# A change to a kernel

A Trainium2 kernel in raw Bass. Each change is traced through the code before it is run; then its result is given, and at the end why.

## The inputs

From the reference program:

~~~python
kernel_name = 'mk_adaln_d1_jaxref_r8_675754'
_drawn_inputs = setup_inputs
def setup_inputs(seed: int=0):
    np.random.seed(seed)
    _w = jnp.asarray
    def _L0_attn_setup():
        import jax, jax.numpy as jnp
        import numpy as np
        B, S, H_DIM = (2, 256, 256)
        N_HEADS, D_HEAD = (16, 128)
        key = jax.random.key(seed)
        k1, k2, k3 = jax.random.split(key, 3)
        x = jax.random.normal(k1, (B, S, H_DIM), dtype=jnp.float32)
        w_qkv = jax.random.normal(k2, (H_DIM, 3 * N_HEADS * D_HEAD), dtype=jnp.float32) * 0.02
        w_o = jax.random.normal(k3, (N_HEADS * D_HEAD, H_DIM), dtype=jnp.float32) * 0.02
        return {'x': x, 'w_qkv': w_qkv, 'w_o': w_o}
    _L0_attn_in = _L0_attn_setup()
    def _L0_ffn_setup():
        import jax, jax.numpy as jnp
        import numpy as np
        DIM = 256
        HID = 704
        ZERO_POINT = 128.0
        def _qlinear(x, wq, scale):
            W = (wq.astype(jnp.float32) - ZERO_POINT) * scale[:, None]
            return jnp.einsum('bsd,hd->bsh', x, W)
        key = jax.random.key(seed)
        ks = jax.random.split(key, 7)
        B, S = (4, 256)
        sg = jax.random.uniform(ks[1], (HID,)) * (0.02 / np.sqrt(DIM)) + 0.0001
        su = jax.random.uniform(ks[3], (HID,)) * (0.02 / np.sqrt(DIM)) + 0.0001
        sd = jax.random.uniform(ks[5], (DIM,)) * (0.02 / np.sqrt(HID)) + 0.0001
        return {'x': jax.random.normal(ks[0], (B, S, DIM), dtype=jnp.float32), 'wq_gate': jax.random.randint(ks[2], (HID, DIM), 0, 32, dtype=jnp.int32), 's_gate': sg, 'wq_up': jax.random.randint(ks[4], (HID, DIM), 0, 32, dtype=jnp.int32), 's_up': su, 'wq_down': jax.random.randint(ks[6], (DIM, HID), 0, 32, dtype=jnp.int32), 's_down': sd}
    _L0_ffn_in = _L0_ffn_setup()
    _L0_c = _w((lambda *s: np.random.randn(*s).astype(np.float32) * 0.05)(2, 256))
    _L0_wmod = _w((lambda *s: np.random.randn(*s).astype(np.float32) * 0.05)(256, 6 * 256) * 256 ** (-0.5))
    _d = {'L0_attn_x': _L0_attn_in['x'], 'L0_attn_w_qkv': _L0_attn_in['w_qkv'], 'L0_attn_w_o': _L0_attn_in['w_o'], 'L0_ffn_wq_gate': _L0_ffn_in['wq_gate'], 'L0_ffn_s_gate': _L0_ffn_in['s_gate'], 'L0_ffn_wq_up': _L0_ffn_in['wq_up'], 'L0_ffn_s_up': _L0_ffn_in['s_up'], 'L0_ffn_wq_down': _L0_ffn_in['wq_down'], 'L0_ffn_s_down': _L0_ffn_in['s_down'], 'L0_c': _L0_c, 'L0_wmod': _L0_wmod}
    _x0 = _d['L0_attn_x']
    _d['L0_attn_x'] = jax.random.normal(jax.random.fold_in(jax.random.key(seed), 1), (2, 1024, 256), dtype=_x0.dtype)
    del _x0
    return _d
def setup_inputs(seed=0):
    import zlib
    import numpy as np
    out = dict(_drawn_inputs(seed))
    spreads = {}
    factors = {'L0_ffn_s_gate': 8.0, 'L0_ffn_s_up': 8.0, 'L0_ffn_s_down': 8.0}
    for name, (base, spread) in spreads.items():
        noise = np.random.default_rng([zlib.crc32(name.encode()), seed]).standard_normal(out[name].shape)
        drawn = base * np.exp(spread * noise) if base else spread * noise
        out[name] = jnp.asarray(drawn.astype(out[name].dtype))
    for name, factor in factors.items():
        out[name] = (out[name] * factor).astype(out[name].dtype)
    return out
~~~

## The kernel

This version passes the check below. Parts that the changes do not touch are left out, as marked.

~~~python
from contextlib import ExitStack
import concourse.bass as bass
from concourse import mybir
F32 = mybir.dt.float32
F32R = mybir.dt.float32r
I32 = mybir.dt.int32
ALU = mybir.AluOpType
ACT = mybir.ActivationFunctionType
AX = mybir.AxisListType
P = 128
BANK = 512
EPS = 1e-5
ZERO_POINT = 128.0
GATE_MIN = 0.25
def adaln_block(nc, x_d, w_qkv_d, w_o_d, wq_gate_d, s_gate_d, wq_up_d, s_up_d, wq_down_d, s_down_d,
                c_d, wmod_d, out_d):
    B, S, D = x_d.shape
    DH = 128
    NH = w_o_d.shape[0] // DH
    HID = wq_gate_d.shape[0]
    SCALE = float(DH) ** -0.5
    DC = D // P
    QT = S // P
    NT = B * QT
    PAIRS = NH // 2
    UNITS = 2 * B
    STEPS = UNITS * QT
    HF = HID // P
    HR = HID - HF * P
    HK = HF + 1
    GU = 2 * HF + 1
    TB = BANK // P
# ... lines 33 to 71 stand in the diff
            return ctx.enter_context(nc.sbuf_tensor(name, shape, dt))
        def pb(name, shape):
            return ctx.enter_context(nc.psum_tensor(name, shape, F32))
        def sem(name):
            return ctx.enter_context(nc.semaphore(name))
# ... lines 77 to 81 left out
        prob = sb("prob", [P, 4, S])
        psumw = sb("psumw", [P, 2, S])
        praw = sb("praw", [P, 2, BANK])
        ysc = sb("ysc", [P, 2, 2 * D])
        wraw = sb("wraw", [P, 3, DC, 2 * DH])
# ... lines 87 to 91 left out
        wvTh = sb("wvTh", [P, 2, DC, P], F32R)
        wvTl = sb("wvTl", [P, 2, DC, P], F32R)
        mvoh = sb("mvoh", [P, DC, 2 * D], F32R)
        mvol = sb("mvol", [P, DC, 2 * D], F32R)
        wguh = sb("wguh", [P, DC, GU * P], F32R)
# ... lines 97 to 100 left out
        ident = sb("ident", [P, P])
        ones = sb("ones", [P, 2])
        gates = sb("gates", [P, 2, B, D])
# ... lines 104 to 111 left out
        rstd = sb("rstd", [P, NT])
        nmax = sb("nmax", [P, 4])
        zsum = sb("zsum", [P, 4])
# ... lines 115 to 128 stand in the diff
        acth = qk[:, 0, 0:3, :].rearrange("p a n -> p (a n)").rearrange("p (k n) -> p k n", k=HK)
        actl = qk[:, 1, 0:3, :].rearrange("p a n -> p (a n)").rearrange("p (k n) -> p k n", k=HK)
        ffnraw = ysc[:, :, :]
        silg = prob[:, 0, :].rearrange("p (a n) -> p a n", a=2)
        act32 = prob[:, 1, :].rearrange("p (a n) -> p a n", a=2)
        score = [pb(f"score{i}", [P, 2, BANK]) for i in range(2)]
        proj = pb("proj", [P, BANK])
        misc = pb("misc", [P, BANK])
# ... lines 137 to 143 stand in the diff
        wmod_in = [sem(f"wmod_in{m}") for m in range(2)] + [sem("wmodg_in")]
        wqkv_in, wo_in = sem("wqkv_in"), sem("wo_in")
        stored = sem("stored")
# ... lines 147 to 152 stand in the diff
        proj_mm, proj_read, proj_hi, first_lo, proj_lo = (sem(n) for n in (
# ... lines 154 to 188 stand in the diff
                return P, n * P, wguh[:, c, s * P:(s + n) * P], wgul[:, c, s * P:(s + n) * P]
            _, k, n, rows = bank
            return (rows, n * D, wdh[0:rows, k:k + n, :].rearrange("p k d -> p (k d)"),
                    wdl[0:rows, k:k + n, :].rearrange("p k d -> p (k d)"))
# ... lines 193 to 198 left out
        def _(sp):
# ... lines 200 to 225 left out
            for n, (w_d, s_d) in enumerate(((wq_gate_d, s_gate_d), (wq_up_d, s_up_d))):
# ... lines 227 to 230 left out
                with nc.allow_non_contiguous_dma(reason="one scale per row"):
                    sp.dma_start(sgu[:, n * HF:(n + 1) * HF],
                                 s_d[0:HF * P].rearrange("(k p) -> p k", p=P)).then_inc(ffnw_in, 16)
                    sp.dma_start(sgu[rem, 2 * HF:GU],
                                 s_d[HF * P:HID].rearrange("(p a) -> p a", a=1)).then_inc(ffnw_in, 16)
# ... lines 236 to 245 stand in the diff
                load_wo(p + 1)
            with sp.Fori(0, PAIRS - 1) as p:
                next_pair(p)
            for t in range(NT):
                sp.wait_ge(out_done, t + 1)
# ... lines 251 to 253 left out
        def _(pool):
# ... lines 255 to 274 left out
            def y_add(n, i, b):
                t = b * QT + i
                pool.wait_ge(y_scaled, n + 1)
                if i == 0:
                    pool.wait_ge(attn_zero, 1)
                for a in range(2):
                    if a:
                        pool.wait_ge(y_added, n * 2 + 1)
# ... lines 283 to 288 stand in the diff
                pool.wait_ge(pool_chain, 2 + t + 1)
                nc.gpsimd.tensor_tensor(x[:, t, :], x[:, t, :], attn[:, t, :], ALU.add).then_inc(resid_done, 1)
            def rstd_block(m, n):
                tiles = slice(n * TB, (n + 1) * TB)
                pool.wait_ge(stats_done, m * NB + n + 1)
                nc.gpsimd.tensor_tensor(rstd[:, tiles], mv[:, tiles, 1], minus_half[:, :], ALU.pow)\
                  .then_inc(rstd_done, 1)
# ... lines 296 to 305 left out
            for c in range(DC):
                nc.gpsimd.tensor_scalar(wdraw[:, c, :], wd_i[:, c, :], -ZERO_POINT, sdn[:, c:c + 1],
                                        ALU.add, ALU.mult).then_inc(ffnw_f, 1)
            def pair(p, first, last):
                for t in range(STEPS):
# ... lines 311 to 318 stand in the diff
                          .then_inc(ffnw_lo, 1)
                    if t == WO_AT:
                        split_wo(p)
# ... lines 322 to 343 stand in the diff
            for n in range(NB * HK):
                k = n % HK
                rows = P if k < HF else HR
# ... lines 347 to 352 left out
        def _(act):
# ... lines 354 to 384 left out
            def hT_blocks(m, n):
                for c in range(DC):
                    hT_block(m, n, c)
# ... lines 388 to 390 left out
                hT_blocks(0, n)
            for g in range(4):
                proj_out(g, 0, g, (proj, misc)[g % 2])
# ... lines 394 to 401 stand in the diff
                for a in range(2):
                    last = nc.scalar.activation(ysc[:, i % 2, a * D:(a + 1) * D],
# ... lines 404 to 420 stand in the diff
                        if k >= 2:
                            act.wait_ge(ffnw_lo, k - 1)
                        nc.scalar.activation(raw, ybank[k % 2][0:rows, 0:cols], ACT.Copy)\
                          .then_inc(ffnw_read, 1)
                        act.wait_ge(ffnw_read, k + 1)
# ... lines 426 to 448 stand in the diff
                    if not (first and t < 4):
                        act.wait_ge(acc_done, p * STEPS + t - 3)
                    nc.scalar.activation(prob[:, t % 4, :], score[t % 2][:, :, :], ACT.Exp,
                                         bias=nmax[:, t % 4:t % 4 + 1], scale=1.0,
                                         accum_out=zsum[:, t % 4:t % 4 + 1]).then_inc(exp_done, 1)
            pair(0, True, False)
            with act.Fori(1, PAIRS - 1) as p:
# ... lines 456 to 472 stand in the diff
                rows = P if k < HF else HR
                act.wait_ge(act_done, n + 1)
# ... lines 475 to 485 left out
        def _(pe):
            def three(out, stat_hi, stat_lo, mov_hi, mov_lo, start, stop):
                nc.tensor.matmul(out, stat_hi, mov_hi, start=start, stop=False)
                nc.tensor.matmul(out, stat_hi, mov_lo, start=False, stop=False)
                return nc.tensor.matmul(out, stat_lo, mov_hi, start=False, stop=stop)
            def modulation(m):
# ... lines 492 to 494 left out
                for n, kind in enumerate((3 * m, 3 * m + 1)):
                    for c2 in range(DC):
                        at = (n * DC + c2) * B
                        for c in range(DC):
                            last = nc.tensor.matmul(misc[:, at:at + B],
# ... lines 500 to 514 stand in the diff
                if m == 1 and n >= 1:
                    pe.wait_ge(act_done, n * HK - 1)
                for c in chunks:
                    for t in range(TB):
                        last = nc.tensor.transpose(xnT_bank(m, n, c)[:, t * P:(t + 1) * P],
                                                   xn_of(m, n)[:, t, c * P:(c + 1) * P], ident[:, :])
                    last.then_inc(xnT_mm, 1)
# ... lines 522 to 561 left out
            def run_y(n, i, m, b, bank=None, after=None):
                c, part = m // 3, m % 3
                if m == 0:
                    signal, count = after or (y_scaled, n + i - 1)
                    if not isinstance(count, int) or count > 0:
                        pe.wait_ge(signal, count)
                st, mov = ((hTh, mvoh), (hTh, mvol), (hTl, mvoh))[part]
                t = b * QT + i
                last = nc.tensor.matmul((ybank[i % 2] if bank is None else bank)[:, :], st[:, c, t * P:(t + 1) * P], mov[:, c, :],
# ... lines 571 to 609 stand in the diff
                        last = nc.tensor.transpose(dst[:, i * P:(i + 1) * P],
                                                   wgu_f[:, s + i, c * P:(c + 1) * P], ident[:, :])
                else:
                    _, k0, n, rows = bank
                    for i in range(n):
                        for c in range(DC):
                            last = nc.tensor.transpose(
                                dst[0:rows, i * D + c * P:i * D + (c + 1) * P],
                                wdraw[:, c, (k0 + i) * P:(k0 + i) * P + rows], ident[:, :])
                last.then_inc(ffnw_mm, 1)
            def pair(p, first, last):
                for t in range(STEPS):
# ... lines 622 to 629 stand in the diff
                        else:
                            pe.wait_ge(proj_lo, p * (4 * UNITS) + 4 * j)
                    if not (first and t < 2):
                        pe.wait_ge(exp_done, p * STEPS + t - 1)
                    run_scores(t, j % 2, t % 2)
                    if not (last and ahead >= UNITS):
                        if ahead >= UNITS and g == half == 0:
                            pe.wait_ge(wqk_lo, p * 2 + 3 + (ahead - UNITS))
# ... lines 638 to 695 stand in the diff
            def run_down(nb):
                if nb:
                    pe.wait_ge(down_free, TB * nb)
                else:
                    pe.wait_ge(y_direct, QT - YP)
                for ks in (range(HF - 1), range(HF - 1, HK)):
                    for t in range(TB):
                        tile = slice(t * P, (t + 1) * P)
                        for k in ks:
                            rows = P if k < HF else HR
                            if t == 0:
                                pe.wait_ge(act_lo, nb * HK + k + 1)
                            last = three(down[t], acth[0:rows, k, tile], actl[0:rows, k, tile],
# ... lines 709 to 719 stand in the diff
        @block.vector
        def _(dve):
            links = [0]
            def link(ins):
                links[0] += 1
                ins.then_inc(dve_chain, 1)
                dve.wait_ge(dve_chain, links[0])
# ... lines 727 to 729 left out
            def statistics(n):
                tiles = range(n * TB, (n + 1) * TB)
                for t in tiles:
                    last = nc.vector.bn_stats(stats[:, t, :], x[:, t, :])
                link(last)
                for t in tiles:
                    last = nc.vector.bn_aggr(mv[:, t, :], stats[:, t, :])
                link(last)
                at = slice(tiles[0], tiles[-1] + 1)
                nc.vector.tensor_scalar_add(mv[:, at, 1], mv[:, at, 1], EPS).then_inc(stats_done, 1)
            def normalise(m, n):
                dve.wait_ge(rstd_done, m * NB + n + 1)
                if m and n or n == 2:
                    dve.wait_ge(xnT_mm, (m * NB + n) * DC)
                for t in range(TB):
                    tt = n * TB + t
                    nc.vector.tensor_scalar(xn_of(m, n)[:, t, :], x[:, tt, :], mv[:, tt, 0:1],
                                            rstd[:, tt:tt + 1], ALU.subtract, ALU.mult).then_inc(xn_done, 1)
# ... lines 748 to 759 left out
            def split_hTs(m, n):
                for c in range(DC):
                    split_hT(m, n, c)
            def first_split(g):
                w, cols = g // 2, slice(g % 2 * BANK, (g % 2 + 1) * BANK)
                dve.wait_ge(proj_hi, g + 1)
                nc.vector.tensor_tensor(qk[:, 0, 2 * w + 1, cols], praw[:, g % 2, :],
# ... lines 767 to 781 stand in the diff
                statistics(n)
            normalise(0, 0)
# ... lines 784 to 802 left out
            def run_acc(p, t):
# ... lines 804 to 807 left out
                else:
                    dve.wait_ge(acc_done, p * STEPS + t)
                    last = nc.vector.scalar_tensor_tensor(psumw[:, par, :], prob[:, buf, :],
                                                          rz[:, buf:buf + 1], psumw[:, par, :],
                                                          ALU.mult, ALU.add)
                last.then_inc(acc_done, 1)
# ... lines 814 to 848 stand in the diff
            with dve.Fori(1, PAIRS - 1) as p:
                pair(p, False, False)
# ... lines 851 to 854 left out
            def residual(t):
                i = t % QT
                if i < YP:
                    dve.wait_ge(y_added, (y_count(PAIRS, 0) + i + 1) * 2)
                else:
# ... lines 860 to 868 stand in the diff
                for a in range(2):
                    last = nc.vector.scalar_tensor_tensor(
                        attn[:, t, :], ylast[i][:, a * D:(a + 1) * D], colsum[:, UNITS - 2 + a, i:i + 1],
                        attn[:, t, :], ALU.mult, ALU.add)
                    if a == 0:
                        link(last)
                last.then_inc(y_direct, 1)
# ... lines 876 to 882 stand in the diff
                nc.vector.tensor_tensor(act32[0:rows, n % 2, :], up[0:rows, :], silg[0:rows, n % 2, :],
                                        ALU.mult).then_inc(act_done, 1)
            def finish(t):
                dve.wait_ge(down_mm, t + 1)
                nc.vector.tensor_tensor(attn[:, t, :], down[t % TB], gates[:, 1, t // QT, :], ALU.mult)\
                  .then_inc(down_free, 1)
# ... lines 889 to 901 stand in the diff
                for k in range(HK):
                    ffn_mult(nb * HK + k)
# ... lines 904 to 935 left out
~~~

## The check

Each version is built for the chip and then run in the instruction-level simulator with its race detector on. The run must end, and the outputs must be finite and agree with the reference within bounds. A version can fail by a data race, a semaphore race, a deadlock, NaN or inf, wrong values, a read of memory that it has not written, or a refusal by the build. The simulator fills memory that was never written with NaN and refuses most reads of bytes that still belong to an earlier tile.

## Change 1, to the kernel above

~~~diff
--- before.py
+++ after.py
@@ -33,39 +33,42 @@
     NB = NT // TB
     assert B == 2 and D == 256 and S == 1024 and NH % 2 == 0 and HR == 64
     UNIT = [(0, 0), (1, 0), (0, 1), (1, 1)]
-    CSTEP = 3
-    T_AT, M0_AT, M1_AT = 5, 12, 14
-    T_EV, M0_EV, M1_EV = 6, 13, 15
-    WO_AT, WQK_AT = 8, (2 * QT + 2, 3 * QT + 2)
+    CSTEP, CEV = 3, (4, 5)
+    T_AT, M0_AT, M1_AT = 6, 13, 14
+    T_EV, M0_EV, M1_EV = 7, 14, 15
+    WO_AT, WQK_AT = 9, (2 * QT + 1, 3 * QT + 1)
     YM = 3 * DC
-    YRANGE = [(0, M0_AT), (M1_EV, STEPS - 1)]
+    YRANGE = [(0, M0_AT - 1), (M1_EV, STEPS - 1)]
     YSUM = [CSTEP, 2 * QT + CSTEP]
-    def y_schedule(phase):
+    def y_schedule(phase, last=False):
         t0, t1 = YRANGE[phase]
-        other = {t: 8 for t in range(CSTEP, STEPS, QT)}
-        other.update({T_AT: 2, M0_AT: 6})
+        other = {t: 2 for t in range(STEPS) if t % QT in (CSTEP, CSTEP + 1) or t == T_AT}
+        if not last:
+            other.update({t: 3 + other.get(t, 0) for t in range(STEPS - QT - 1, STEPS)})
         done = {t0 - 1: 0}
         for t in range(t0, t1 + 1):
-            load = QT * YM - done[t - 1] + sum(other.get(u, 0) for u in range(t, t1 + 1))
-            n = max(0, -(-load // (t1 - t + 1)) - other.get(t, 0))
-            limit = 3 if t == M1_EV else 2 * YM if t <= YSUM[phase] + 1 else QT * YM
-            done[t] = min(done[t - 1] + n, limit) if t < t1 else QT * YM
+            goal, end = (2 * YM, YSUM[phase] + 1) if t <= YSUM[phase] + 1 else (QT * YM, t1)
+            load = goal - done[t - 1] + sum(other.get(u, 0) for u in range(t, end + 1))
+            n = max(0, -(-load // (end - t + 1)) - other.get(t, 0))
+            done[t] = min(done[t - 1] + n, 3 if t == M1_EV else goal) if t < end else goal
         return done
     YDONE = [y_schedule(phase) for phase in range(2)]
-    def y_matmuls(t):
+    YDONE_LAST = [y_schedule(phase, True) for phase in range(2)]
+    def y_matmuls(t, last=False):
         for phase, (t0, t1) in enumerate(YRANGE):
             if t0 <= t <= t1:
-                return phase, range(YDONE[phase][t - 1], YDONE[phase][t])
+                done = (YDONE_LAST if last else YDONE)[phase]
+                return phase, range(done[t - 1], done[t])
         return 0, range(0)
-    def y_scales(t):
+    def y_scales(t, last=False):
         tiles = []
         for phase in range(2):
             for i in range(QT):
-                done = min(u for u, n in YDONE[phase].items() if n >= (i + 1) * YM)
-                if t == max(done + 1, YSUM[phase]):
+                done = min(u for u, n in (YDONE_LAST if last else YDONE)[phase].items() if n >= (i + 1) * YM)
+                if t == max(done + 1, YSUM[phase] + (1 if i == 1 else 0)):
                     tiles.append((phase, i))
         return tiles
-    assert y_scales(STEPS) == [(1, QT - 1)]
+    assert y_scales(STEPS) == y_scales(STEPS, True) == [(1, QT - 1)]
     ctx = ExitStack()
     with ctx:
         def sb(name, shape, dt=F32):
@@ -115,14 +118,14 @@
         rz = sb("rz", [P, 4])
         colsum = sb("colsum", [P, UNITS, QT])
         wmod = prob[:, 0:3, :].rearrange("p a n -> p (a n)").rearrange("p (c n) -> p c n", c=DC)
+        gtmp = wraw[:, 0:2, :, :].rearrange("p w c n -> p (w c n)")
         htmp = [attn[:, NT - TB:NT, :].rearrange("p (a t) d -> p a (t d)", a=2),
-                prob[:, 3, :].rearrange("p (a n) -> p a n", a=2)]
+                gtmp.rearrange("p (a n) -> p a n", a=2)]
         xn_praw, xn_ysc = (m[:, :, :].rearrange("p a n -> p (a n)").rearrange("p (t d) -> p t d", t=TB)
                            for m in (praw, ysc))
         xn_prob = prob[:, 3, :].rearrange("p (t d) -> p t d", t=TB)
         scbc = woraw[:, :, :].rearrange("p a n -> p (a n)").rearrange("p (c b n) -> p c b n", c=DC, b=B)
         wgate = gates[:, :, :, :]
-        gtmp = psumw[:, 1, :].rearrange("p (g b d) -> p g b d", g=2, b=B)
         wgu_f = attn[:, 0:GU, :]
         wgu_i = attn[:, 0:GU, :].bitcast(I32)
         wd_i = wdraw[:, :, :].bitcast(I32)
@@ -137,7 +140,7 @@
         ybank = [pb(f"ybank{i}", [P, BANK]) for i in range(2)]
         four = [score[0][:, 0, :], score[0][:, 1, :], score[1][:, 0, :], score[1][:, 1, :]]
         YP = QT // 2
-        ylast = [ybank[0], proj, ybank[1], four[0], four[1], ybank[0], proj, ybank[1]]
+        ylast = [ybank[0], proj, four[0], four[1], ybank[1], ybank[0], proj, ybank[1]]
         down = [ybank[0][:, 0:D], ybank[1][:, 0:D], proj[:, 0:D], misc[:, 0:D]]
         x_in = [sem(f"x_in{i}") for i in range(NB)]
         c_in, ffnw_in = sem("c_in"), sem("ffnw_in")
@@ -147,6 +150,7 @@
         const_done, pool_chain, dve_chain = sem("const_done"), sem("pool_chain"), sem("dve_chain")
         siluc_done, scbc_done, mod_mm, gate_mm, gate_read, mod_done = (sem(n) for n in (
             "siluc_done", "scbc_done", "mod_mm", "gate_mm", "gate_read", "mod_done"))
+        gates_done = sem("gates_done")
         stats_done, rstd_done, xn_done = sem("stats_done"), sem("rstd_done"), sem("xn_done")
         xnT_mm, hT_hi, hT_lo = sem("xnT_mm"), sem("hT_hi"), sem("hT_lo")
         wqk_hi, wqk_lo, wo_hi, wo_lo = sem("wqk_hi"), sem("wqk_lo"), sem("wo_hi"), sem("wo_lo")
@@ -154,35 +158,42 @@
             "proj_mm", "proj_read", "proj_hi", "first_lo", "proj_lo"))
         score_mm, max_done, exp_done, rz_done, acc_done = (sem(n) for n in (
             "score_mm", "max_done", "exp_done", "rz_done", "acc_done"))
-        misc_mm, misc_hi, misc_free = sem("misc_mm"), sem("misc_hi"), sem("misc_free")
+        sums_mm, sums_done = sem("sums_mm"), sem("sums_done")
+        wvo_mm, wvo_hi, wvo_lo = sem("wvo_mm"), sem("wvo_hi"), sem("wvo_lo")
         y_mm, y_scaled, y_added, y_direct, resid_done = (sem(n) for n in (
             "y_mm", "y_scaled", "y_added", "y_direct", "resid_done"))
-        ffnw_f, ffnw_mm, ffnw_read, ffnw_hi, ffnw_lo, attn_zero = (sem(n) for n in (
-            "ffnw_f", "ffnw_mm", "ffnw_read", "ffnw_hi", "ffnw_lo", "attn_zero"))
+        ffnw_f, ffnw_mm, ffnw_read, ffnw_hi, ffnw_lo, ffnw_split, attn_zero = (sem(n) for n in (
+            "ffnw_f", "ffnw_mm", "ffnw_read", "ffnw_hi", "ffnw_lo", "ffnw_split", "attn_zero"))
         gu_mm, sil_done, act_done, act_hi, act_lo = (sem(n) for n in (
             "gu_mm", "sil_done", "act_done", "act_hi", "act_lo"))
         down_mm, down_free, out_done = sem("down_mm"), sem("down_free"), sem("out_done")
         def f32(ap):
             return ap.bitcast(F32)
+        WVO = 1 + DC
         def y_count(p, phase):
             return p * 2 * QT + (0 if phase else -QT)
-        MISC = 7
-        M_T, M_C0, M_M0, M_M1, M_C1, M_C2, M_C3 = range(MISC)
+        def sums_count(p, j, half):
+            return p * (2 * UNITS) + 2 * j + half + 1
         def xn_of(m, n):
             return (xn_praw, xn_ysc, xn_ysc, xn_prob)[n] if m == 0 else xn_praw
         def xnT_bank(m, n, c):
             if m == 0:
                 return four[n * DC + c] if n < 2 else (misc, ybank[0], ybank[1], misc)[(n - 2) * DC + c][:, :]
-            return four[c if n else DC + c]
-        def misc_n(p, what):
-            return p * MISC + what + 1
+            return four[DC + c]
         def proj_at(t):
             return (t + 1) // QT + 1, (t + 1) % QT // 2, (t + 1) % 2
         ffn_banks = [("gu", c, s, min(4, GU - s)) for c in range(DC) for s in range(0, GU, 4)]
         ffn_banks += [("dn", k, min(2, HF - k), P) for k in range(0, HF, 2)] + [("dn", HF, 1, HR)]
-        FFN_AT, GATE_AT = 4, 3
-        assert FFN_AT + len(ffn_banks) < YRANGE[1][0]
+        FFN_AT = dict(enumerate((4, 6, 8, 10, 11, 12, 14, 16, 22, 24)))
+        FFN_OF = {t: k for k, t in FFN_AT.items()}
+        FFN_Y = 2 * -(-GU // 4)
+        GATE_AT = (3, 5)
+        assert len(ffn_banks) == len(FFN_AT) and DC == 2
         HT_AT = {2: 0, 3: 1}
+        GUARD_AT = (4, 6, 8, 10)
+        STAT_AT, NORM_AT = 28, 30
+        def gu_bank(n, half):
+            return four[2 * ((n + 1) % 2) + half]
         def ffn_views(bank):
             if bank[0] == "gu":
                 _, c, s, n = bank
@@ -236,10 +247,10 @@
             sp.dma_start(wd_i, wq_down_d.rearrange("(c p) k -> p c k", p=P)).then_inc(ffnw_in, 16)
             with nc.allow_non_contiguous_dma(reason="one scale per row"):
                 sp.dma_start(sdn[:, :], s_down_d.rearrange("(c p) -> p c", p=P)).then_inc(ffnw_in, 16)
-            sp.wait_ge(gate_mm, 1)
+            sp.wait_ge(gate_mm, 2)
             load_wo(0)
             def next_pair(p):
-                sp.wait_ge(misc_mm, misc_n(p, M_T))
+                sp.wait_ge(wvo_mm, p * WVO + 1)
                 sp.wait_ge(wqk_lo, p * 2 + 2)
                 load_qkv(p + 1)
                 sp.wait_ge(wo_lo, p + 1)
@@ -283,6 +294,8 @@
                     nc.gpsimd.tensor_tensor(attn[:, t, :], attn[:, t, :], ysc[:, i % 2, a * D:(a + 1) * D],
                                             ALU.add).then_inc(y_added, 1)
             def residual(t):
+                if t == 0:
+                    pool.wait_ge(gates_done, 1)
                 pool.wait_ge(y_added, (y_count(PAIRS - 1, 1) + t + 1) * 2)
                 nc.gpsimd.tensor_tensor(attn[:, t, :], attn[:, t, :], gates[:, 0, 0, :], ALU.mult)\
                   .then_inc(pool_chain, 1)
@@ -311,8 +324,8 @@
                     ahead, g, half = proj_at(t)
                     if half and not (last and ahead >= UNITS):
                         proj_split(p * (4 * UNITS) + 4 * ahead + g, ahead % 2, g)
-                    k = t - 1 - FFN_AT
-                    if first and 0 <= k < len(ffn_banks):
+                    if first and FFN_OF.get(t - 1, FFN_Y) < FFN_Y:
+                        k = FFN_OF[t - 1]
                         rows, cols, hi, lo = ffn_views(ffn_banks[k])
                         pool.wait_ge(ffnw_hi, k + 1)
                         nc.gpsimd.tensor_tensor(lo, ffnraw[0:rows, k % 2, 0:cols], f32(hi), ALU.subtract)\
@@ -322,22 +335,23 @@
                     if t in WQK_AT and not last:
                         split_wqk(p + 1, WQK_AT.index(t))
                     if first and t == YRANGE[1][0]:
-                        pool.wait_ge(ffnw_mm, len(ffn_banks))
+                        pool.wait_ge(ffnw_mm, FFN_Y)
                         nc.gpsimd.memset(attn[:, :, :], 0.0).then_inc(attn_zero, 1)
                     if t == 0 and not first:
                         y_add(y_count(p, 0) - 1, QT - 1, 0)
-                    for phase, tile in y_scales(t):
+                    for phase, tile in y_scales(t, last):
                         if not (first and phase == 0):
                             y_add(y_count(p, phase) + tile, tile, 1 - phase)
                             if last and phase:
                                 residual(tile)
+                    if last and t == STAT_AT:
+                        rstd_block(1, 0)
             pair(0, True, False)
             with pool.Fori(1, PAIRS - 1) as p:
                 pair(p, False, False)
             pair(PAIRS - 1, False, True)
             y_add(y_count(PAIRS, 0) - 1, QT - 1, 0)
             residual(QT - 1)
-            rstd_block(1, 0)
             for i in range(YP):
                 y_add(y_count(PAIRS, 0) + i, i, 1)
             rstd_block(1, 1)
@@ -394,8 +408,8 @@
             hT_blocks(0, 2)
             def y_scale(n, i, b, sums, bank=None):
                 act.wait_ge(y_mm, n + 1)
-                if i == 0:
-                    act.wait_ge(misc_free, sums)
+                if i % (QT // 2) == 0:
+                    act.wait_ge(sums_done, sums + (i > 0))
                 if not isinstance(n, int) or n >= 2:
                     act.wait_ge(y_added, n * 2 - 2)
                 bank = ybank[i % 2] if bank is None else bank
@@ -404,17 +418,33 @@
                                                 bank[:, a * D:(a + 1) * D], ACT.Copy,
                                                 scale=colsum[:, 2 * b + a, i:i + 1])
                 last.then_inc(y_scaled, 1)
+            def sum_rows(n, unit, half):
+                act.wait_ge(sums_mm, n)
+                for i in range(QT // 2):
+                    at = half * (QT // 2) + i
+                    tile = misc[:, i * P:(i + 1) * P]
+                    last = nc.scalar.activation(tile, tile, ACT.Copy, accum_out=colsum[:, unit, at:at + 1])
+                last.then_inc(sums_done, 1)
             def pair(p, first, last):
                 for t in range(STEPS):
-                    if first and t == GATE_AT + 1:
-                        act.wait_ge(gate_mm, 1)
-                        for n in range(2):
-                            nc.scalar.activation(gtmp[:, n, :, :], ybank[n][:, :], ACT.Copy)\
+                    for half in range(2):
+                        if t % QT == CEV[half] and not (first and t < QT):
+                            j = t // QT - 1
+                            sum_rows(sums_count(p, j, half), j % UNITS, half)
+                    for n in range(2):
+                        if first and t == GATE_AT[n] + 1:
+                            act.wait_ge(gate_mm, n + 1)
+                            nc.scalar.activation(gates[:, n, :, :], ybank[n][:, :], ACT.Copy)\
                               .then_inc(gate_read, 1)
                     if first and t in HT_AT:
                         hT_block(0, NB - 1, HT_AT[t])
-                    k = t - 1 - FFN_AT
-                    if first and 0 <= k < len(ffn_banks):
+                    if first and FFN_OF.get(t - 1, 0) >= FFN_Y:
+                        k = FFN_OF[t - 1]
+                        rows, cols, hi, _ = ffn_views(ffn_banks[k])
+                        act.wait_ge(ffnw_mm, k + 1)
+                        nc.scalar.activation(hi, misc[0:rows, 0:cols], ACT.Copy).then_inc(ffnw_hi, 1)
+                    elif first and t - 1 in FFN_OF:
+                        k = FFN_OF[t - 1]
                         rows, cols, hi, _ = ffn_views(ffn_banks[k])
                         raw = ffnraw[0:rows, k % 2, 0:cols]
                         act.wait_ge(ffnw_mm, k + 1)
@@ -426,23 +456,23 @@
                         nc.scalar.activation(hi, raw, ACT.Copy).then_inc(ffnw_hi, 1)
                     if t == 0 and not first:
                         y_scale(y_count(p, 0) - 1, QT - 1, 0, None)
-                    for phase, tile in y_scales(t):
+                    for phase, tile in y_scales(t, last):
                         if not (first and phase == 0):
                             y_scale(y_count(p, phase) + tile, tile, 1 - phase,
-                                    misc_n(p, M_C1 if phase else -1))
+                                    sums_count(p, 1 if phase else -1, 0))
                     ahead, g, half = proj_at(t)
                     if half and not (last and ahead >= UNITS):
                         proj_out(p * (4 * UNITS) + 4 * ahead + g, ahead % 2, g)
                     if t == T_EV:
-                        act.wait_ge(misc_mm, misc_n(p, M_T))
-                        nc.scalar.activation(wvTh[:, :, :, :], misc[:, :], ACT.Copy).then_inc(misc_hi, 1)
+                        act.wait_ge(wvo_mm, p * WVO + 1)
+                        nc.scalar.activation(wvTh[:, :, :, :], misc[:, :], ACT.Copy).then_inc(wvo_hi, 1)
                     if t == WO_AT:
                         act.wait_ge(wo_in, p * 16 + 16)
                         nc.scalar.activation(woh[:, :, :], woraw[:, :, :], ACT.Copy).then_inc(wo_hi, 1)
-                    for c, at, what in ((0, M0_EV, M_M0), (1, M1_EV, M_M1)):
+                    for c, at in enumerate((M0_EV, M1_EV)):
                         if t == at:
-                            act.wait_ge(misc_mm, misc_n(p, what))
-                            nc.scalar.activation(mvoh[:, c, :], misc[:, :], ACT.Copy).then_inc(misc_hi, 1)
+                            act.wait_ge(wvo_mm, p * WVO + 2 + c)
+                            nc.scalar.activation(mvoh[:, c, :], ybank[c][:, :], ACT.Copy).then_inc(wvo_hi, 1)
                     if t in WQK_AT and not last:
                         split_wqk(p + 1, WQK_AT.index(t))
                     act.wait_ge(max_done, p * STEPS + t + 1)
@@ -456,17 +486,18 @@
                 pair(p, False, False)
             pair(PAIRS - 1, False, True)
             y_scale(y_count(PAIRS, 0) - 1, QT - 1, 0, None)
+            hT_blocks(1, 0)
             for i in range(YP):
-                y_scale(y_count(PAIRS, 0) + i, i, 1, misc_n(PAIRS, -1), ylast[i])
-                if i == 1:
-                    hT_blocks(1, 0)
+                if i < 2:
+                    sum_rows(sums_count(PAIRS, -1, i), UNITS - 1, i)
+                y_scale(y_count(PAIRS, 0) + i, i, 1, sums_count(PAIRS, -1, 0), ylast[i])
             def ffn_act(n):
                 k = n % HK
                 rows = P if k < HF else HR
                 act.wait_ge(gu_mm, n + 1)
                 if n >= 2:
                     act.wait_ge(act_done, n - 1)
-                nc.scalar.activation(silg[0:rows, n % 2, :], four[2 * (n % 2)][0:rows, :], ACT.Silu)\
+                nc.scalar.activation(silg[0:rows, n % 2, :], gu_bank(n, 0)[0:rows, :], ACT.Silu)\
                   .then_inc(sil_done, 1)
             def ffn_hi(n):
                 k = n % HK
@@ -500,15 +531,15 @@
                                                     wmod[:, c, kind * D + c2 * P:kind * D + (c2 + 1) * P],
                                                     siluc[:, c, :], start=c == 0, stop=c == DC - 1)
                 last.then_inc(mod_mm, 1)
-            def gate_rows():
-                pe.wait_ge(scbc_done, 1)
-                pe.wait_ge(wmod_in[2], 32)
-                for n in range(2):
-                    for b in range(B):
-                        for c in range(DC):
-                            last = nc.tensor.matmul(ybank[n][:, b * D:(b + 1) * D], scbc[:, c, b, :],
-                                                    wgate[:, n, c, :],
-                                                    start=c == 0, stop=c == DC - 1)
+            def gate_rows(n):
+                if n == 0:
+                    pe.wait_ge(scbc_done, 1)
+                    pe.wait_ge(wmod_in[2], 32)
+                    pe.wait_ge(hT_hi, 3 * DC + 1)
+                for b in range(B):
+                    for c in range(DC):
+                        last = nc.tensor.matmul(ybank[n][:, b * D:(b + 1) * D], scbc[:, c, b, :],
+                                                wgate[:, n, c, :], start=c == 0, stop=c == DC - 1)
                 last.then_inc(gate_mm, 1)
             def transpose_xn(m, n, chunks=range(DC)):
                 pe.wait_ge(xn_done, m * NT + (n + 1) * TB)
@@ -571,39 +602,54 @@
                                         start=m == 0, stop=m == YM - 1)
                 if m == YM - 1:
                     last.then_inc(y_mm, 1)
-            def run_colsum(p, par, done, what):
-                pe.wait_ge(acc_done, done)
-                wait_misc(p, what)
-                for kt in range(QT):
-                    last = nc.tensor.matmul(misc[:, kt:kt + 1], psumw[:, par, kt * P:(kt + 1) * P],
-                                            ones[:, 0:1], start=True, stop=True)
-                last.then_inc(misc_mm, 1)
-            def wait_misc(p, what):
-                if what != M_T or not isinstance(p, int) or p > 0:
-                    pe.wait_ge(misc_free, misc_n(p, what) - 1)
-            def run_wvT(p):
+            def run_sums(p, j, half, ffn=0):
+                if ffn:
+                    pe.wait_ge(ffnw_split, ffn)
+                n = sums_count(p, j, half)
+                if half == 0:
+                    pe.wait_ge(acc_done, p * STEPS + (j + 1) * QT)
+                if half == 0 and j == 0:
+                    pe.wait_ge(wvo_lo, p * WVO + 1)
+                else:
+                    pe.wait_ge(sums_done, n - 1)
+                for i in range(QT // 2):
+                    at = half * (QT // 2) + i
+                    last = nc.tensor.transpose(misc[:, i * P:(i + 1) * P],
+                                               psumw[:, j % 2, at * P:(at + 1) * P], ident[:, :])
+                last.then_inc(sums_mm, 1)
+            def run_wvT(p, first):
                 pe.wait_ge(wqkv_in, p * 48 + 48)
-                wait_misc(p, M_T)
+                if not first:
+                    pe.wait_ge(sums_done, sums_count(p, -1, 1))
                 for a in range(2):
                     for c in range(DC):
                         at = (a * DC + c) * P
                         last = nc.tensor.transpose(misc[:, at:at + P], wraw[:, 2, c, a * DH:(a + 1) * DH],
                                                    ident[:, :])
-                last.then_inc(misc_mm, 1)
-            def run_mvo(p, c, what):
-                pe.wait_ge(wo_lo, p + 1)
-                wait_misc(p, what)
+                last.then_inc(wvo_mm, 1)
+            def run_mvo(p, c, first):
+                if c == 0:
+                    pe.wait_ge(wo_lo, p + 1)
+                    pe.wait_ge(wvo_lo, p * WVO + 1)
+                if first:
+                    pe.wait_ge(ffnw_read, FFN_Y - 1 + c)
+                else:
+                    pe.wait_ge(y_scaled, y_count(p, 1) - 1 + c)
                 for a in range(2):
-                    last = three(misc[:, a * D:(a + 1) * D], wvTh[:, a, c, :], wvTl[:, a, c, :],
+                    last = three(ybank[c][:, a * D:(a + 1) * D], wvTh[:, a, c, :], wvTl[:, a, c, :],
                                  woh[:, a, :], wol[:, a, :], True, True)
-                last.then_inc(misc_mm, 1)
+                last.then_inc(wvo_mm, 1)
             def run_ffn_transposes(k):
-                if k == 0:
-                    pe.wait_ge(gate_read, 2)
+                if k < 2:
+                    pe.wait_ge(gate_read, k + 1)
                     pe.wait_ge(ffnw_f, GU + DC)
-                if k >= 2:
+                elif 2 <= k < FFN_Y:
                     pe.wait_ge(ffnw_read, k - 1)
-                bank, dst = ffn_banks[k], ybank[k % 2]
+                elif k >= FFN_Y:
+                    pe.wait_ge(sums_done, sums_count(0, (FFN_AT[k] - CSTEP - 1) // QT - 1, 1))
+                    if k > FFN_Y:
+                        pe.wait_ge(ffnw_split, k - FFN_Y)
+                bank, dst = ffn_banks[k], ybank[k % 2] if k < FFN_Y else misc
                 if bank[0] == "gu":
                     _, c, s, n = bank
                     for i in range(n):
@@ -622,8 +668,8 @@
                     j, qt = t // QT, t % QT
                     ahead, g, half = proj_at(t)
                     if qt == CSTEP and not (first and j == 0):
-                        what = (-1, M_C0, M_C1, M_C2)[j]
-                        run_colsum(p, (j - 1) % 2, p * STEPS + j * QT, what)
+                        through_misc = [k for k, at in FFN_AT.items() if k >= FFN_Y and at < t]
+                        run_sums(p, j - 1, 0, len(through_misc) if first else 0)
                     if qt == 0:
                         if first and j == 0:
                             pe.wait_ge(first_lo, 4)
@@ -638,58 +684,44 @@
                         if first and ahead == 2 and g == half == 0:
                             pe.wait_ge(hT_lo, NB * DC)
                         run_proj(p * (4 * UNITS) + 4 * ahead + g, ahead % UNITS, g, half)
-                    phase, ms = y_matmuls(t)
+                    phase, ms = y_matmuls(t, last)
                     if not (first and phase == 0):
                         for m in ms:
                             if phase and m == 0:
-                                pe.wait_ge(misc_free, misc_n(p, M_M0))
-                                if first:
-                                    pe.wait_ge(ffnw_lo, len(ffn_banks))
+                                pe.wait_ge(wvo_lo, p * WVO + 2)
                             if phase and m == 3:
-                                pe.wait_ge(misc_free, misc_n(p, M_M1))
+                                pe.wait_ge(wvo_lo, p * WVO + 3)
                             run_y(y_count(p, phase), m // YM, m % YM, 1 - phase)
                     if first and t == 1:
                         transpose_xn(0, 3, (0,))
                     if first and t == 2:
                         pe.wait_ge(hT_hi, 2 * DC + 1)
                         transpose_xn(0, 3, (1,))
-                    if first and t == GATE_AT:
-                        pe.wait_ge(hT_hi, 3 * DC + 1)
-                        gate_rows()
-                    k = t - FFN_AT
-                    if first and 0 <= k < len(ffn_banks):
-                        run_ffn_transposes(k)
+                    if first and t in GATE_AT:
+                        gate_rows(GATE_AT.index(t))
+                    if first and t in FFN_OF:
+                        run_ffn_transposes(FFN_OF[t])
+                    if qt == CSTEP + 1 and not (first and j == 0):
+                        run_sums(p, j - 1, 1)
                     if t == T_AT:
-                        run_wvT(p)
+                        run_wvT(p, first)
                     if t == M0_AT:
-                        pe.wait_ge(misc_free, misc_n(p, M_T))
-                        run_mvo(p, 0, M_M0)
+                        run_mvo(p, 0, first)
                     if t == M1_AT:
-                        run_mvo(p, 1, M_M1)
+                        run_mvo(p, 1, first)
             pair(0, True, False)
             with pe.Fori(1, PAIRS - 1) as p:
                 pair(p, False, False)
             pair(PAIRS - 1, False, True)
-            n = y_count(PAIRS, 0)
-            last_but_one = (exp_done, PAIRS * STEPS - 1)
-            after = [(y_scaled, n - 1), (proj_read, PAIRS * 4 * UNITS), (y_scaled, n), last_but_one, last_but_one,
-                     (y_scaled, n + 1), (y_scaled, n + 2), (y_scaled, n + 3)]
-            for i in range(QT):
-                if i == YP + 1:
-                    run_colsum(PAIRS - 1, (UNITS - 1) % 2, PAIRS * STEPS, M_C3)
-                    pe.wait_ge(exp_done, PAIRS * STEPS)
-                    transpose_xn(1, 0)
-                for m in range(YM):
-                    run_y(n, i, m, 1, ylast[i], after[i])
-            def gate_up(nb):
+            def gate_up(nb, ks):
                 cols = slice(nb * BANK, (nb + 1) * BANK)
-                for k in range(HK):
+                for k in ks:
                     n = nb * HK + k
                     if n >= 2:
                         pe.wait_ge(act_done, n - 1)
                     for half, slot in enumerate((k, HF + k) if k < HF else (2 * HF,)):
                         for c in range(DC):
-                            last = three(four[2 * (n % 2) + half], wguh[:, c, slot * P:(slot + 1) * P],
+                            last = three(gu_bank(n, half), wguh[:, c, slot * P:(slot + 1) * P],
                                          wgul[:, c, slot * P:(slot + 1) * P], hTh[:, c, cols],
                                          hTl[:, c, cols], c == 0, c == DC - 1)
                     last.then_inc(gu_mm, 1)
@@ -709,11 +741,26 @@
                                          wdh[0:rows, k, :], wdl[0:rows, k, :], k == 0, k == HK - 1)
                         if k == HK - 1:
                             last.then_inc(down_mm, 1)
+            n = y_count(PAIRS, 0)
+            after = [(y_scaled, n - 1), (proj_read, PAIRS * 4 * UNITS), (exp_done, PAIRS * STEPS - 1),
+                     (exp_done, PAIRS * STEPS - 1), (y_scaled, n), (y_scaled, n + 1),
+                     (y_scaled, n + 2), (y_direct, 1)]
+            for i in range(QT):
+                if i == YP - 1:
+                    pe.wait_ge(exp_done, PAIRS * STEPS)
+                    transpose_xn(1, 0)
+                if i == YP + 1:
+                    run_sums(PAIRS - 1, UNITS - 1, 0)
+                    pe.wait_ge(hT_lo, (NB + 1) * DC)
+                    gate_up(0, (0,))
+                    run_sums(PAIRS - 1, UNITS - 1, 1)
+                for m in range(YM):
+                    run_y(n, i, m, 1, ylast[i], after[i])
             pe.wait_ge(y_scaled, n + YP)
-            pe.wait_ge(y_direct, 1)
             for nb in range(NB):
-                pe.wait_ge(hT_lo, NB * DC + (nb + 1) * DC)
-                gate_up(nb)
+                if nb:
+                    pe.wait_ge(hT_lo, (NB + nb + 1) * DC)
+                gate_up(nb, range(HK) if nb else range(1, HK))
                 if nb + 1 < NB:
                     transpose_xn(1, nb + 1)
                 run_down(nb)
@@ -767,15 +814,14 @@
                                         f32(qk[:, 0, 2 * w, cols]), ALU.subtract).then_inc(first_lo, 1)
             def gate_guard():
                 dve.wait_ge(gate_read, 2)
-                g = gtmp.rearrange("p g b d -> p (g b d)")
-                out = gates[:, :, :, :].rearrange("p g b d -> p (g b d)")
-                link(nc.vector.scalar_tensor_tensor(out, g, -1.0, g, ALU.mult, ALU.max))
+                g = gates[:, :, :, :].rearrange("p g b d -> p (g b d)")
+                link(nc.vector.scalar_tensor_tensor(gtmp, g, -1.0, g, ALU.mult, ALU.max))
                 yield
-                link(nc.vector.tensor_scalar_max(out, out, GATE_MIN))
+                link(nc.vector.tensor_scalar_max(gtmp, gtmp, GATE_MIN))
                 yield
                 link(nc.vector.tensor_scalar(g, g, 0.0, 2.0, ALU.is_ge, ALU.mult))
                 yield
-                link(nc.vector.scalar_tensor_tensor(out, g, -1.0, out, ALU.add, ALU.mult))
+                nc.vector.scalar_tensor_tensor(g, g, -1.0, gtmp, ALU.add, ALU.mult).then_inc(gates_done, 1)
                 yield
             for n in range(2):
                 dve.wait_ge(x_in[n], 16)
@@ -814,35 +860,41 @@
             def run_rz(p, t):
                 dve.wait_ge(exp_done, p * STEPS + t + 1)
                 nc.vector.reciprocal(rz[:, t % 4:t % 4 + 1], zsum[:, t % 4:t % 4 + 1]).then_inc(rz_done, 1)
-            def colsum_out(p, what, unit):
-                dve.wait_ge(misc_mm, misc_n(p, what))
-                nc.vector.tensor_copy(colsum[:, unit, :], misc[:, 0:QT]).then_inc(misc_free, 1)
-            def misc_lo(n, lo, hi):
-                dve.wait_ge(misc_hi, n + 1)
-                nc.vector.tensor_tensor(lo, misc[:, :], f32(hi), ALU.subtract).then_inc(misc_free, 1)
+            def statistics2(n):
+                dve.wait_ge(resid_done, (n + 1) * TB)
+                statistics(n)
+            def wvo_split(n, bank, lo, hi):
+                dve.wait_ge(wvo_hi, n + 1)
+                nc.vector.tensor_tensor(lo, bank[:, :], f32(hi), ALU.subtract).then_inc(wvo_lo, 1)
             def pair(p, first, last):
                 for t in range(STEPS):
                     j, qt = t // QT, t % QT
-                    if qt == CSTEP and not (first and j == 0):
-                        colsum_out(p, (-1, M_C0, M_C1, M_C2)[j], (j - 1) % UNITS)
                     run_max(p, t)
                     if first and t == 0:
                         normalise(0, 3)
                         split_hTs(0, 2)
                     if t == T_EV:
-                        misc_lo(p * 3, flat(wvTl), flat(wvTh))
-                    if t == M0_EV:
-                        misc_lo(p * 3 + 1, mvol[:, 0, :], mvoh[:, 0, :])
-                    if t == M1_EV:
-                        misc_lo(p * 3 + 2, mvol[:, 1, :], mvoh[:, 1, :])
+                        wvo_split(p * WVO, misc, flat(wvTl), flat(wvTh))
+                    for c, at in enumerate((M0_EV, M1_EV)):
+                        if t == at:
+                            wvo_split(p * WVO + 1 + c, ybank[c], mvol[:, c, :], mvoh[:, c, :])
+                    if first and FFN_OF.get(t - 1, 0) >= FFN_Y:
+                        rows, cols, hi, lo = ffn_views(ffn_banks[FFN_OF[t - 1]])
+                        dve.wait_ge(ffnw_hi, FFN_OF[t - 1] + 1)
+                        nc.vector.tensor_tensor(lo, misc[0:rows, 0:cols], f32(hi), ALU.subtract)\
+                          .then_inc(ffnw_split, 1)
                     if first and t in HT_AT:
                         split_hT(0, NB - 1, HT_AT[t])
-                    if first and t > GATE_AT + 1:
-                        next(guard, None)
+                    if last and t in GUARD_AT:
+                        next(guard)
                     if not (first and t < 2):
                         run_acc(p, t - 2)
                     if not (first and t < 1):
                         run_rz(p, t - 1)
+                    if last and t == STAT_AT:
+                        statistics2(0)
+                    if last and t == NORM_AT:
+                        normalise(1, 0)
             def flat(ap):
                 return ap[:, :, :, :].rearrange("p a c n -> p (a c n)")
             pair(0, True, False)
@@ -860,9 +912,6 @@
                     dve.wait_ge(y_direct, i - YP + 1)
                 link(nc.vector.tensor_tensor(attn[:, t, :], attn[:, t, :], gates[:, 0, 1, :], ALU.mult))
                 nc.vector.tensor_tensor(x[:, t, :], x[:, t, :], attn[:, t, :], ALU.add).then_inc(resid_done, 1)
-            def statistics2(n):
-                dve.wait_ge(resid_done, (n + 1) * TB)
-                statistics(n)
             def add_y(i):
                 t = (B - 1) * QT + i
                 dve.wait_ge(y_mm, y_count(PAIRS, 0) + i + 1)
@@ -876,7 +925,7 @@
             def ffn_mult(n):
                 k = n % HK
                 rows = P if k < HF else HR
-                up = four[2 * (n % 2) + 1] if k < HF else four[2 * (n % 2)][HR:2 * HR, :]
+                up = gu_bank(n, 1) if k < HF else gu_bank(n, 0)[HR:2 * HR, :]
                 dve.wait_ge(sil_done, n + 1)
                 if n >= 2:
                     dve.wait_ge(act_lo, n - 1)
@@ -889,13 +938,11 @@
                 dve.wait_ge(down_free, t + 1)
                 nc.vector.tensor_tensor(attn[:, t, :], attn[:, t, :], x[:, t, :], ALU.add)\
                   .then_inc(out_done, 1)
-            statistics2(0)
-            colsum_out(PAIRS - 1, M_C3, UNITS - 1)
-            normalise(1, 0)
+            split_hTs(1, 0)
+            statistics2(1)
             dve.wait_ge(y_added, y_count(PAIRS, 0) * 2)
+            dve.wait_ge(sums_done, sums_count(PAIRS, -1, 1))
             add_y(YP)
-            statistics2(1)
-            split_hTs(1, 0)
             for i in range(YP + 1, QT):
                 add_y(i)
             for nb in range(NB):
~~~

### Trace

**Step 1. The hunks in order, no judgement.**
- Schedule constants: adds `CEV = (4, 5)`, moves `T_AT/M0_AT/M1_AT` to 6/13/14, their `_EV` steps to 7/14/15, and `WO_AT`/`WQK_AT`. `y_schedule` gains `last` and a `goal`. `y_scales` uses `YSUM[phase] + (1 if i == 1 else 0)`. `YSUM = [CSTEP, 2 * QT + CSTEP]` is unchanged.
- `gtmp` moves from psumw to `wraw[:, 0:2]`, and `htmp[1]` moves from prob to `gtmp`.
- `ylast` is reordered. Semaphores `sums_mm`, `sums_done`, `wvo_mm/hi/lo`, `gates_done`, `ffnw_split` are added, and `misc_*` goes. `FFN_AT` becomes a table, and `gu_bank` and the guard/statistics steps are new.
- SP waits `gate_mm` 2 and `wvo_mm`.
- Pool: `residual(0)` waits `gates_done`, only FFN banks 0..5 are split there, and `rstd_block(1, 0)` moves into the last pair.
- ACT: `y_scale` waits `sums_done`, `sum_rows` is new (misc to colsum by `accum_out`), gates are evacuated in place, and FFN banks 6..9 are read from misc.
- PE: gate rows split in two, `run_sums` transposes psumw into misc, mvo goes to `ybank[c]`, and the tail is reordered.
- DVE: `colsum_out` is removed, `wvo_split` added, the guard moves to the last pair, and `statistics2(0)`/`normalise(1, 0)` move early.

Constants: QT 8, STEPS 32, UNITS 4, PAIRS 8, YM 6, DC 2, HK 6, GU 11, WVO 3.

**Step 2. FFN banks.** There are 6 "gu" banks and 4 "dn", so 10, matching the ten entries of `FFN_AT`; `FFN_Y` = 2*3 = 6. Bank k=2 at t=8 waits `ffnw_read` 1, and k=5 at t=12 waits 4, each the read of k-2. Then `run_mvo(0)` at t=13 waits 5 (the read of k=4, ybank[0]) and `run_mvo(1)` at t=14 waits 6 (k=5, ybank[1]). These counts fit.

**Step 3. Gates in place.** Does ACT overwrite `gates[:, n]` while it still holds weights? `gate_rows(n)` reads only `wgate[:, n, c, :]`, and ACT waits `gate_mm, n + 1`. Half n is dead by then. SP's `gate_mm, 2` covers both readers of scbc.

**Step 4. Removed PE wait `ffnw_lo, len(ffn_banks)`.** Can y_scale overwrite ysc while Pool still reads ffnraw? Pool's last such read is at its t=13 (k=5), before `proj_split` at t=14. PE at t=16 waits `proj_lo` 8, which needs that split. Tile 0's last y matmul is issued at t=16 after that wait, since t=15 is limited to 3. `y_mm` 1 therefore follows Pool's read.

**Step 5. psumw reuse after `colsum_out` leaves DVE.** Unit 2's accumulation starts at DVE t=18 on `psumw[:, 0]`. `run_max` at t=18 needs PE's score of t=18, issued after the transposes of t=11 and 12. That is ordered by PE's in-order completion.

**Step 6. misc sharing on PE in the first pair.** wvT runs at t=6. Sums of unit 0 run at t=11 (waits `wvo_lo` 1) and t=12 (waits `sums_done` 1). k=6 at t=14 waits `sums_count(0, 0, 1)` = 2, and k=7 at t=16 waits `ffnw_split` 1. At t=19, `through_misc` is [6, 7], so PE waits `ffnw_split` 2 and `sums_done` 2. The PE side is consistent.

**Step 7. Who increments `sums_done`, and when?** The only increment is ACT's own `last.then_inc(sums_done, 1)` in `sum_rows`, called under `if t % QT == CEV[half] and not (first and t < QT)`. In the first pair this is ACT t = 12, 13, 20, 21, 28, 29. After t=13 the value is 2; it reaches 3 only at ACT t=20.

**Step 8. When does ACT wait on it?** `y_scale` has `if i % (QT // 2) == 0: act.wait_ge(sums_done, sums + (i > 0))`. For phase 1, `sums = sums_count(p, 1, 0)`, which for p=0 is 0 + 2 + 0 + 1 = 3. The step comes from `y_scales`.

Phase 1 by hand, from `YRANGE[1]` = (15, 31) and `YSUM[1]` = 19. For t up to 20, goal = 12 and end = 20. `other` is 2 at t=19 and 20.
- t=15: load = 12 + 4 = 16, ceil(16/6) = 3, limit 3, so done is 3.
- t=16: load = 9 + 4 = 13, ceil(13/5) = 3, so done is 6.

Tile 0 is complete at t=16. Its step is max(17, 19 + 0) = 19, as the added 1 applies only to i == 1. So `y_scales(19)` contains (1, 0), and the guard `not (first and phase == 0)` lets it through.

**Step 9. ACT at t=19 of pair 0.** `19 % 8` is 3, which is not in `CEV`, so no `sum_rows` precedes the wait in this step. ACT then reaches `act.wait_ge(sums_done, 3)` with the semaphore at 2. The increment to 3 sits behind it in the same instruction stream, at t=20. Could another engine supply it? PE raises `sums_mm` and waits `sums_done`; DVE and Pool never increment it in the printed changes. Nothing can release ACT.

**Step 10. Is the step perhaps shifted elsewhere?** `CSTEP, CEV = 3, (4, 5)` and the unchanged `YSUM` line settle the numbers. Phase 0 has the same shape: t=0 gives 4 matmuls and t=1 gives 3, so tile 0 is complete at t=1. Its step is max(2, 3) = 3, whose wait is 8p - 1 with the increment at t=4. Pair 1 would thus stop too: 7 needed, 6 given.

**Step 11. What happens around the stopped ACT.** ACT never issues exp of t=19. PE needs `exp_done` 20 at t=21 and stops, DVE stops on `exp_done`, and Pool stops on `y_scaled`. SP stays in its waits and the run cannot end.

**Step 12. Remaining places.** `gtmp` on `wraw[:, 0:2]` is written at last-pair t=4. Its last weight split is at pair 6, t=25, and PE's `wqk_lo` wait puts that before pair 7's scores. hT_block's lines are left out, so which htmp half it takes is not verified. In the tail, `sum_rows` comes before `y_scale` for each i, unlike the in-pair order.

**Step 13. Weighing.** The self-wait of ACT on `sums_done` at t=19 of pair 0 is certain on every schedule, since it is program order on one queue. No race was found before it. The forecast is a deadlock in the first pair.

Verdict before the run: it deadlocks (chance of passing: 4 in 100).

### Result

The version deadlocked.

~~~text
DeadlockException: Deadlock detected!
simulate(): machine quiescent with 44 timeline(s) still parked — deadlock:
  core 0 I-226: parked on SemWait { wait: SyncWait { sync_type: semaphore, id: 148, ant_name: Some("y_scaled"), wait_mode: sem_ge_imm, wait_value: Some(1), wait_reg: None }, receive_overhead_ns: 8 }
  core 0 I-2503: parked on SemWait { wait: SyncWait { sync_type: semaphore, id: 143, ant_name: Some("sums_done"), wait_mode: sem_ge_imm, wait_value: Some(3), wait_reg: None }, receive_overhead_ns: 29 }
~~~

## Trying a fix

Step 9 found it. The message's I-2503, parked on `sums_done` at wait value 3, is ACT's wait for tile 0 at t=19. I-226, parked on `y_scaled` at 1, follows from it. `YSUM` must follow `CEV[0]`, so both phases scale from the step that sums; `CEV` can stay.

~~~diff
--- before.py
+++ after.py
@@ -40,5 +40,5 @@
     YM = 3 * DC
     YRANGE = [(0, M0_AT - 1), (M1_EV, STEPS - 1)]
-    YSUM = [CSTEP, 2 * QT + CSTEP]
+    YSUM = [CEV[0], 2 * QT + CEV[0]]
     def y_schedule(phase, last=False):
         t0, t1 = YRANGE[phase]
~~~

Tile 0 is scaled at t=4 and t=20, just after `sum_rows` of the same step. Recounted, phase 1 holds 12 matmuls at t=21 and tile 1 is scaled at t=22; phase 0 scales it at t=6. Tile 7 still falls at `STEPS` in both schedules, and tile 3 is added by Pool step 25, before `STAT_AT`. Bank reuse waits stay satisfiable. The remaining risk is a hidden fault in the left-out `htmp` lines or the tail. Chance of passing: 84 in 100.

The patched version passed the check.

The run confirms that summing before scaling ends the deadlock; the patched version was not run on a chip. The patch cures the fault. It gives up one step: tile 0 scales at 4 and 20, and tile 2's matmuls open at 6 and 22. Setting `CEV[0]` to `CSTEP` would also put the sum before the scale. "is ACT's wait" is unproven: the message names no engine, and PE's wait in `run_sums(0, 1, 1)` also asks for 3.

## Why change 1 failed

The rule comes from the code: one engine's stream runs in order, so its wait cannot be met by its own later increment. Before the change PE made these sums by matmuls in `run_colsum`, and DVE copied them to `colsum` in `colsum_out` at step `CSTEP` and raised `misc_free` for ACT. The producer stood in another stream, so scaling at that same step was safe.

A chip would hang too (not run), since no increment can reach the wait; the page "Debugging Trainium Hangs" of the Trainium skill names unsatisfiable semaphore waits as a cause of hangs.

The trace in hindsight. The forecast was right. Step 9 decided it, and steps 7 and 8 supply the numbers, which recount correctly, as does the 8p - 1 of step 10.

Step 11 is false in "PE needs `exp_done` 20 at t=21 and stops". PE stops earlier, at t=20, in `run_sums(0, 1, 1)`, on `sums_done` 4 - 1 = 3.

Step 12 is false in "`sum_rows` comes before `y_scale` for each i". The code has `if i < 2`, so that holds only for i 0 and 1.

Step 4 rests partly on `proj_split`, whose body is left out, and step 12 leaves open which `htmp` half `hT_block` uses. The failing run stopped before the first `y_scale` write to `ysc` and before the guard's writes to `gtmp`, so it does not settle these in full. The patched version keeps both arrangements and met no fault there in the simulator.

To carry over. When a change moves the producer of a semaphore onto the engine that also waits for it, compute the loop step of each wait and of each increment, and check that the increment comes first in that engine's own program order.
